# A change to a kernel

A Trainium2 kernel in raw Bass. Each change is traced through the code before it is run; then its result is given, and at the end why.

## The inputs

From the reference program:

~~~python
kernel_name = 'mk_conv_attn_hybrid_d2_conv_nhwc256_r4_748602'
~~~

The reference program's inputs, by name, type and shape:

~~~text
x: float32 [8, 16, 16, 64]
L0_conv_om_kernel: float32 [3, 3, 64, 27]
L0_conv_om_bias: float32 [27]
L0_conv_kernel: float32 [576, 64]
L0_conv_bias: float32 [1, 1, 1, 64]
L1_attn_ln_gamma: float32 [64]
L1_attn_ln_beta: float32 [64]
L1_attn_f_in_proj_w: float32 [256, 64]
L1_attn_f_conv_w: float32 [128, 1, 4]
L1_attn_f_conv_b: float32 [128]
L1_attn_f_x_proj_w: float32 [48, 128]
L1_attn_f_dt_proj_w: float32 [128, 16]
L1_attn_f_dt_proj_b: float32 [128]
L1_attn_f_A_log: float32 [128, 16]
L1_attn_f_D: float32 [128]
L1_attn_f_out_proj_w: float32 [64, 128]
L1_attn_b_in_proj_w: float32 [256, 64]
L1_attn_b_conv_w: float32 [128, 1, 4]
L1_attn_b_conv_b: float32 [128]
L1_attn_b_x_proj_w: float32 [48, 128]
L1_attn_b_dt_proj_w: float32 [128, 16]
L1_attn_b_dt_proj_b: float32 [128]
L1_attn_b_A_log: float32 [128, 16]
L1_attn_b_D: float32 [128]
L1_attn_b_out_proj_w: float32 [64, 128]
L1_ffn_W_gat: float32 [64, 16]
L1_ffn_att_src: float32 [4, 4]
L1_ffn_att_dst: float32 [4, 4]
L1_ffn_b_gat: float32 [16]
L1_ffn_ln_gamma: float32 [16]
L1_ffn_ln_beta: float32 [16]
L1_ffn_W1: float32 [4, 64, 128]
L1_ffn_b1: float32 [4, 128]
L1_ffn_W2: float32 [4, 128, 64]
L1_ffn_b2: float32 [4, 64]
L1_ffn_edge_index: int32 [2, 262144]
~~~

## The kernel

This version passes the check below. Parts that the changes do not touch are left out, as marked.

~~~python
from contextlib import ExitStack
import concourse.bass as bass
from concourse import mybir
P = 128
BATCH, HEIGHT, WIDTH, C = 8, 16, 16, 64
SEQ = HEIGHT * WIDTH
T = BATCH * SEQ
NT = T // P
K2 = 9
OM = 3 * K2
OMW = 32
DI, DS, DTR, TAPS = 128, 16, 16, 4
SEQP = SEQ + 2 * (TAPS - 1)
HALF = T // 2
EDGES = 262144
EPP = EDGES // P
LAST = T - 1
HI, LO = 32, 64
HCH = 296
CHUNKS = [(e, min(HCH, EPP - e)) for e in range(0, EPP, HCH)]
CAP = 56
W = 56
ROUNDS = CAP // 8
OMQ = 4
TPQ = NT // OMQ
POOL_TAPS = 5
NPO = T // P
W_AT = (0, 14, 28, 42, W)
# ... lines 29 to 35 stand in the diff
FOLD = C + ROW
JB = 6
J_BANK = ((0, 6, 2), (6, 12, 3), (12, 16, 0))
WMAMBA = 2 * 8 * 16
HID = 2 * C
LW = 32
BIG = 1.0e30
LEFT_COLUMN = 8 + (P // LW) * 33
LEFT_ROUND = 4 + 8 * LEFT_COLUMN
# ... lines 45 to 49 left out
AX = mybir.AxisListType.X
# ... lines 51 to 61 left out
def program(nc, a, out):
    with ExitStack() as ctx:
# ... lines 64 to 67 left out
        ps = ctx.enter_context(nc.psum_tensor("ps", [P, 8, 512], F32))
        def banks(lo, n, parts=P):
            return ps[0:parts, lo:lo + n, :].rearrange("p b n -> p (b n)")
        class Arena:
            def __init__(self, name, words):
                self.mem, self.words, self.top = sb(name, [P, words]), words, 0
            def __call__(self, n, dt=F32, parts=P):
                lo, words = self.top, n if dt != BF16 else (n + 1) // 2
                self.top += words
                assert self.top <= self.words, self.top
                v = self.mem[0:parts, lo:lo + words]
                return v if dt == F32 else v.bitcast(dt)
        ident = sb("ident", [P, P])
# ... lines 81 to 99 left out
        in_w = [sb(f"in_w{d}", [P, 2 * DI]) for d in range(2)]
        w_tap = [sb(f"w_tap{d}", [P, TAPS // 2, DI]) for d in range(2)]
        vec = [sb(f"vec{d}", [P, 3]) for d in range(2)]
        xp_w = [sb(f"xp_w{d}", [P, 96]) for d in range(2)]
        xd_w = [sb(f"xd_w{d}", [DTR, DI]) for d in range(2)]
        dt_w = [sb(f"dt_w{d}", [P, DI]) for d in range(2)]
        dp_w = [sb(f"dp_w{d}", [DTR, DI]) for d in range(2)]
# ... lines 107 to 137 left out
        dig = sb("dig", [P, 2, CAP])
        base_b = sb("base_b", [P, P], BF16)
        ell = sb("ell", [P, 2, W])
        ell_i = sb("ell_i", [P, 3, W], I32)
        src_idx = sb("src_idx", [P, W], I32)
        jslot = sb("jslot", [P, 2, W])
        pen = sb("pen", [P, NPO, W])
# ... lines 145 to 147 left out
        nleft = sb("nleft", [P, 2])
        nleft_i = sb("nleft_i", [1, 2], I32)
# ... lines 150 to 168 left out
        o_wt = [g4[:].rearrange("p h x j -> p (h x j)")[0:C, DI * d:DI * d + DI] for d in range(2)]
# ... lines 170 to 179 left out
        ar = Arena("arena", 26800)
        one_hi = ar(HI * HCH, BF16).rearrange("p (v e) -> p v e", v=HI)
        one_lo = ar(LO * HCH, BF16).rearrange("p (v e) -> p v e", v=LO)
        s_buf = [ar(K2 * SEQ).rearrange("p (k y x) -> p k y x", k=K2, x=WIDTH)]
        s_t = [ar(2 * K2 * P).rearrange("p (n q) -> p n q", n=2 * K2) for _ in range(2)]
        xk = [ar(2 * K2 * C).rearrange("p (t n) -> p t n", t=2) for _ in range(2)]
        wy = ar(NT * K2 * HEIGHT).rearrange("p (t k y) -> p t k y", t=NT, k=K2)
        wy_end = ar.top
        ar.top = 0
        src_i = ar(EPP, I32)
        dst_i = ar(EPP, I32)
        e_tmp = ar(EPP)
        e_tm2 = ar(EPP)
        e_int = ar(EPP, I32)
        x_dup = ar(NT * 2 * C).rearrange("p (t r c) -> p t r c", t=NT, r=2)
        ar.top = wy_end
        cw_b = [ar(TAPS * DI).rearrange("p (k c) -> p k c", k=TAPS) for _ in range(2)]
        om_t = s_t[1].rearrange("p n q -> p (n q)")[:, 0:TPQ * P]
        ar.top = 0
        xnt = ar(BATCH * SEQP).rearrange("p (b s) -> p b s", b=BATCH)
        x0_at = ar.top
        xs, zs, dtv, uu = ([ar(T)] for _ in range(4))
        bc3 = [ar(T, BF16) for _ in range(2)]
        wg_t = xs[0][0:HE, 0:2 * C]
        loop_at = ar.top
        da = [ar(HALF) for _ in range(2)]
        hh = [ar(HALF) for _ in range(2)]
        gg = [ar(HALF) for _ in range(2)]
        x1_at = ar.top
# ... lines 209 to 224 stand in the diff
        hid = [ar(HID * 8) for _ in range(2)]
        assert ar.top <= x0_at + 2 * T
        ar.top = x0_at + 2 * T
        a_e, b_e = (ar(HEADS * NPO * W).rearrange("p (h j w) -> p h j w", h=HEADS, j=NPO) for _ in range(2))
        eo = ar(NPO * EXP * C).rearrange("p (j e c) -> p j e c", j=NPO, e=EXP)
        assert ar.top <= x1_at
        diff_t = b_e.rearrange("p h j w -> p (h j w)")[:, 0:T // 2]
        left_p = b_e.rearrange("p h j w -> p (h j w)")[:, 0:EXP * NPO * LW].rearrange("p (x j w) -> p x j w", x=EXP, j=NPO)
        ar.top = x1_at
        left_w = ar(HEADS * NPO * LW).rearrange("p (h j w) -> p h j w", h=HEADS, j=NPO)
        assert ar.top <= x1_at + T
# ... lines 236 to 238 left out
        def chunk_exp(wc):
            return banks(2, 2)[:, 0:HEADS * NPO * wc].rearrange("p (h j w) -> p h j w", h=HEADS, j=NPO)
# ... lines 241 to 244 left out
        ar.top = x1_at + T
        prod = ar(HE * NPO * WC_MAX)
        ar.top = x1_at + 2 * T
# ... lines 248 to 251 left out
        cmp1, cmp2 = (ar(NPO * EXP * EXP).rearrange("p (j a b) -> p j a b", j=NPO, a=EXP) for _ in range(2))
        br = Arena("arena2", 10528)
        xpad = br(BATCH * (HEIGHT + 2) * (WIDTH + 2)).rearrange("p (b y x) -> p b y x", b=BATCH, x=WIDTH + 2)
        xc = br(T, parts=C).rearrange("p (b q) -> p b q", b=BATCH)
        wx = br(NT * K2 * WIDTH).rearrange("p (t k x) -> p t k x", t=NT, k=K2)
        xn2 = wx.rearrange("p t k x -> p (t k x)")[:, 0:NT * 2 * C].rearrange("p (t r c) -> p t r c", t=NT, r=2)
        s2_at = br.top
        s_buf.append(br(K2 * SEQ).rearrange("p (k y x) -> p k y x", k=K2, x=WIDTH))
        s_rows = [b.rearrange("p k y x -> p k (y x)") for b in s_buf]
# ... lines 261 to 276 stand in the diff
        tab_d = nc.dram_tensor("node_rows", [T, ROW], F32).ap()
        cnt_d = nc.dram_tensor("hist_scratch", [4, T], F32).ap()
        left_d = nc.dram_tensor("left_scratch", [1, P * (ROW + 1)], F32).ap()
        names = """x_in edge_in wconv_in gb_in wmamba_in cw_in wffn_in att_in pool_step xdup_in ident_ready const_ready dve_step act_step
            xt_ready stats_ready pair_ready var_ready std_ready gn_ready xhat_ready xhat2_ready xc_ready
            ompad_ready omt_psum omt_ready om_ready om_read off_ready abs_step wx_ready
            hat_ready s_ready s2_ready st_psum st_ready xk_psum xk_ready conv_out t1_ready
            onehot_ready onehot_used hist_ready hist_out hist_back
            ln_var ln_std res_ready res_out res_back xn_ready xn2_ready xnt_psum xnt_ready taps_ready
# ... lines 286 to 292 stand in the diff
        s = {n: sem(n) for n in names}
        block = ctx.enter_context(nc.Block())
        PRE = ("f_", "b_")
        edge_v = a["edges"].rearrange("r (p e) -> r p e", p=P)
        @block.sync
        def _(sp):
            x_tiles = a["x"].rearrange("(t p) c -> p t c", p=P)
            for r in range(2):
                sp.dma_start(x_dup[:, :, r, :], x_tiles).then_inc(s["xdup_in"], 16)
# ... lines 302 to 307 left out
            sp.dma_start(b_cv[:], a["bias"]).then_inc(s["wconv_in"], 16)
# ... lines 309 to 311 left out
            for d, pre in enumerate(PRE):
                sp.dma_start(cw_b[d], a[pre + "conv_w"].to_broadcast([P, TAPS * DI])
                             .rearrange("p (k c) -> p k c", k=TAPS)).then_inc(s["cw_in"], 16)
                for r in range(2):
                    sp.dma_start(in_w[d][C * r:C * r + C, :], a[pre + "in_w"]).then_inc(s["cw_in"], 16)
            for d, pre in enumerate(PRE):
                sp.dma_start(vec[d][:], a[pre + "vec"]).then_inc(s["wmamba_in"], 16)
                sp.dma_start(xd_w[d][:], a[pre + "xd_w"]).then_inc(s["wmamba_in"], 16)
                for r in range(3):
                    sp.dma_start(xp_w[d][:, 32 * r:32 * r + 32], a[pre + "xp_w"][:, DTR:DTR + 2 * DS]).then_inc(s["wmamba_in"], 16)
                sp.dma_start(dp_w[d][:], a[pre + "dp_w"]).then_inc(s["wmamba_in"], 16)
                sp.dma_start(neg_a[d][:], a[pre + "a_log"]).then_inc(s["wmamba_in"], 16)
                sp.dma_start(o_w[d][:, 0:C], a[pre + "o_w"]).then_inc(s["wmamba_in"], 16)
# ... lines 325 to 337 left out
            for g in range(NT // TPQ):
                sp.wait_ge(s["res_ready"], g + 1)
                sp.dma_start(res_d.rearrange("(t p) c -> p t c", p=P)[:, TPQ * g:TPQ * g + TPQ], x_tok[:, TPQ * g:TPQ * g + TPQ]).then_inc(s["res_out"], 16)
            sp.wait_ge(s["res_out"], 16 * (NT // TPQ))
            sp.wait_ge(s["xn_ready"], NT // TPQ)
            sp.dma_start(resb, res_d.rearrange("(p j) c -> p j c", p=P)).then_inc(s["res_back"], 16)
            sp.wait_ge(s["hist_ready"], 1)
# ... lines 345 to 350 left out
            sp.dma_start(last[:], tab_d[LAST:T, :].to_broadcast([P, ROW])).then_inc(s["last_in"], 16)
# ... lines 352 to 358 left out
        def _(g):
            k = Link(g, s["pool_step"])
            k(g.memset(ident[:], 0.0))
            k(g.affine_select(out=ident[:], in_=ident[:], compare_op=ALU.not_equal, fill=1.0, base=0,
                              pattern=[[-1, P]], channel_multiplier=1))
            g.sem_inc(s["ident_ready"], 1)
# ... lines 365 to 405 left out
            for i in range(NT):
# ... lines 407 to 421 left out
                elif i == 7:
                    g.wait_ge(s["wmamba_in"], WMAMBA)
                    for d in range(2):
                        g.tensor_tensor(diag_d[d][:], ident[:], vec[d][:, 2:3].to_broadcast([P, P]), ALU.mult).then_inc(s["diag_ready"], 1)
                        g.wait_ge(s["diag_ready"], d + 1)
            for d in range(2):
                g.wait_ge(s["mid_ready"], d + 1)
                g.tensor_tensor(bc3[d][0:32, :], r1[0:32, :], bc3[d][0:32, :], ALU.subtract).then_inc(s["bc_ready"], 1)
                g.wait_ge(s["dt_ready"], d + 1)
                g.tensor_tensor(uu[d], dtv[d], xs[d], ALU.mult).then_inc(s["uu_ready"], 1)
            g.wait_ge(s["bc_ready"], 2)
            for blk in range(4):
                with g.Fori(0, DS // 2) as it:
                    for e in range(2):
                        n = it * 2 + (16 * blk + e)
                        g.wait_ge(s["scan_ready"], n + 3)
                        g.wait_ge(s["c_ready"], n + 2)
                        g.wait_ge(s["g_used"], n + 1)
                        g.tensor_tensor(gg[e], hh[e], cs[e], ALU.mult).then_inc(s["g_ready"], 1)
            g.sem_inc(s["pause_step"], 1)
            g.wait_ge(s["left_known"], 1)
# ... lines 443 to 476 left out
        def _(pe):
# ... lines 478 to 540 left out
            for i in range(NT):
                pe.wait_ge(s["s_ready"], i + 1)
                pe.wait_ge(s["s2_ready"], i + 1)
                for q in range(3):
# ... lines 545 to 547 left out
                    for v in range(6):
                        t = 6 * q + v
                        m = pe.transpose(ps[:, 2 * (n % 2) + v // 4, (v % 4) * P:(v % 4) * P + P],
                                         s_rows[i % 2][:, t // 2, (t % 2) * P:(t % 2) * P + P], ident[:])
                    m.then_inc(s["st_psum"], 1)
                if i < NT - 2:
                    xk_part(4 + 2 * i)
                if i == NT - 2:
# ... lines 556 to 558 left out
                    pe.wait_ge(s["xk_ready"], 2 * NT)
                    pe.matmul(ps[0:HE, 7, 0:2 * C], w_gat[:], cent, start=True, stop=True).then_inc(s["fold_psum"], 1)
                    pe.matmul(ps[:, 7, 192:192 + HE], cent, w_gat[:], start=True, stop=True).then_inc(s["fold_psum"], 1)
                elif i == NT - 1:
# ... lines 563 to 567 left out
                if i == NT - 2:
                    pe.wait_ge(s["fold_ready"], 3)
                    pe.matmul(ps[:, 7, 192 + HE:192 + ROW], wg_t, att_blk, start=True, stop=True).then_inc(s["fold_psum"], 1)
                if i < NT - 2:
# ... lines 572 to 574 left out
            pe.wait_ge(s["own_ready"], 1)
            pe.wait_ge(s["fold_ready"], 7)
            for c in range(CAP):
                m = pe.matmul(ps[:, 7, 0:P], tri[:], own1[:, c, :], start=(c == 0), stop=(c == CAP - 1))
            m.then_inc(s["base_psum"], 1)
            conv_tail(NT - 1)
            for i in range(NT):
                if i in (0, NT - TPQ):
                    pe.wait_ge(s["xn2_ready"], 1 + (i > 0))
# ... lines 584 to 652 stand in the diff
                for q in range(2):
                    m = pe.matmul(ps[:, 6 * e + q, :], sel[:, i0].to_broadcast([96, P]),
                                  bc3[d][0:96, hf * HALF + 512 * q:hf * HALF + 512 * q + 512], start=True, stop=True)
                m.then_inc(s["b_psum"], 1)
            def rows_c(d, hf, i0, n):
                pe.wait_ge(s["c_ready"], n + 1)
                for q in range(2):
                    m = pe.matmul(ps[:, 2 + q, :], sel[:, i0].to_broadcast([96, P]),
                                  bc3[d][0:96, hf * HALF + 512 * q:hf * HALF + 512 * q + 512], start=True, stop=True)
                m.then_inc(s["c_psum"], 1)
            def add_state(n, e):
                pe.wait_ge(s["g_ready"], n + 3)
                for q in range(2):
                    m = pe.matmul(ps[:, 4 + q, :], ident[:], gg[e][:, 512 * q:512 * q + 512], start=False, stop=True, skip_group_check=True)
                m.then_inc(s["g_used"], 1)
            def first_rows(blk):
                d, hf = blk // 2, blk % 2
                pe.wait_ge(s["bc_ready"], d + 1)
                for e in range(2):
                    rows(d, hf, slice(e, e + 1), 16 * blk + e, e)
                    rows_c(d, hf, slice(DS + e, DS + e + 1), 16 * blk + e)
            pe.wait_ge(s["z_ready"], 4)
            pe.wait_ge(s["rest_ready"], 4)
            pe.wait_ge(s["diag_ready"], 2)
            first_rows(0)
            for blk in range(4):
                d, hf = blk // 2, blk % 2
                for e in range(2):
                    rows(d, hf, slice(2 + e, 3 + e), 16 * blk + 2 + e, e)
                    rows_c(d, hf, slice(DS + 2 + e, DS + 3 + e), 16 * blk + 2 + e)
                if blk:
                    pe.wait_ge(s["yg_ready"], blk)
                for q in range(2):
                    c0 = hf * HALF + 512 * q
                    pe.matmul(ps[:, 4 + q, :], diag_d[d][:], xs[d][:, c0:c0 + 512], start=True, stop=True)
# ... lines 688 to 702 left out
            def out_first(grp):
                j0, j1, bank = J_BANK[grp]
                for j in range(j0, j1, 2):
                    pe.matmul(ps[:, bank, FOLD * (j - j0):FOLD * (j - j0) + 2 * FOLD], res_t[:, j // 2, :], fold, start=(j == j0), stop=True,
                              skip_group_check=True)
                for j in range(j0, j1):
                    pe.matmul(token_out(grp, j), zs[0][:, j:T:NPO], o_w[0][:], start=False, stop=True, skip_group_check=True)
            pe.wait_ge(s["rest_t_ready"], 1)
            pe.wait_ge(s["yg_ready"], 2)
            pe.wait_ge(s["c_ready"], 4 * DS + 1)
# ... lines 713 to 716 left out
            pe.wait_ge(s["scan_ready"], 4 * DS + 1)
            out_first(2)
            pe.wait_ge(s["yg_ready"], 4)
            for grp in range(3):
                for j in range(J_BANK[grp][0], J_BANK[grp][1]):
                    m = pe.matmul(token_out(grp, j), zs[1][:, j:T:NPO], o_w[1][:], start=False, stop=True, skip_group_check=True)
# ... lines 723 to 749 left out
            for n in range(2 * EXP):
# ... lines 751 to 753 left out
                for r in range(2):
                    rr = slice(C * r, C * r + C)
# ... lines 756 to 761 left out
        def _(act):
# ... lines 763 to 768 left out
            for b in range(BATCH):
                f(xpad[C:P, b, 1:1 + HEIGHT, 0:WIDTH], ps[C:P, b // 2, (b % 2) * SEQ:(b % 2) * SEQ + SEQ].rearrange("p (y x) -> p y x", x=WIDTH),
                  ACT.Identity, scale=gnv[C:P, 1, b:b + 1], bias=gnv[C:P, 2, b:b + 1]).then_inc(s["xhat2_ready"], 1)
            act.wait_ge(s["xhat_ready"], BATCH)
            f(xc.rearrange("p b (y x) -> p b y x", x=WIDTH), xpad[0:C, :, 1:1 + HEIGHT, 1:1 + WIDTH], ACT.Copy).then_inc(s["xc_ready"], 1)
            f(pause[:, 3:4], ident[:, 0:1], ACT.Sigmoid)
            act.wait_ge(s["omt_psum"], 1)
            f(om_t, ps[:, 4, :], ACT.Copy).then_inc(s["omt_ready"], 1)
            def hats(q):
                ii = slice(TPQ * q, TPQ * q + TPQ)
                act.wait_ge(s["off_ready"], q + 1)
                f(wx[:, ii], wx[:, ii], ACT.Abs, bias=pl[:]).then_inc(s["abs_step"], 1)
                f(wy[:, ii], wy[:, ii], ACT.Abs, bias=ph[:]).then_inc(s["abs_step"], 1)
                act.wait_ge(s["abs_step"], 2 * q + 1)
                f(wx[:, ii], wx[:, ii], ACT.Relu, scale=-1.0, bias=1.0)
                act.wait_ge(s["abs_step"], 2 * q + 2)
                f(wy[:, ii], wy[:, ii], ACT.Relu, scale=-1.0, bias=1.0)
                f(msk[:, ii], om[:, ii, 2 * K2:OM], ACT.Sigmoid).then_inc(s["hat_ready"], 1)
            def xk_copy(n):
                b, tau, hf = n // 4, (n // 2) % 2, n % 2
                act.wait_ge(s["xk_psum"], n + 1)
                if b >= 2:
                    act.wait_ge(s["conv_out"], 2 * b - 2)
                f(xk[b % 2][:, tau, 288 * hf:288 * hf + 288], ps[:, 7, 0:288], ACT.Copy).then_inc(s["xk_ready"], 1)
            def ln_root(n):
                sl = slice(TPQ * (n // 2), TPQ * (n // 2) + TPQ)
                act.wait_ge(s["ln_var"], n + 1)
                f(lns[:, 4, sl], lns[:, 3, sl], ACT.Sqrt).then_inc(s["ln_std"], 1)
            for n in range(4):
                xk_copy(n)
            hats(0)
            for i in range(NT):
                if i >= 2:
                    act.wait_ge(s["conv_out"], i - 1)
                for q in range(3):
                    n = 3 * i + q
                    act.wait_ge(s["st_psum"], n + 1)
# ... lines 806 to 813 stand in the diff
                    f(wg_t, ps[0:HE, 7, 0:2 * C], ACT.Copy).then_inc(s["fold_ready"], 1)
                    for r in range(2):
                        rr, at = slice(C * r, C * r + C), FOLD * r + C
# ... lines 817 to 822 stand in the diff
                        rr, at = slice(C * r, C * r + C), FOLD * r + C + HE
                        f(fold[rr, at:at + HEADS], ps[rr, 7, 192 + HE:192 + ROW], ACT.Copy).then_inc(s["fold_ready"], 1)
                elif i == NT - 1:
                    act.wait_ge(s["fold_psum"], 5)
# ... lines 827 to 833 stand in the diff
                sl = slice(0, NT - TPQ) if part == 0 else slice(NT - TPQ, NT)
                act.wait_ge(s["xn_ready"], 3 + part)
# ... lines 836 to 841 stand in the diff
            for part in range(2):
                act.wait_ge(s["xnt_psum"], part + 1)
                bb = slice(0, 6) if part == 0 else slice(6, 8)
                for r in range(2):
                    rr = slice(C * r, C * r + C)
                    f(xnt[rr, bb, TAPS - 1 - r:TAPS - 1 - r + SEQ], ps[rr, 3 * part:3 + part, :].rearrange("p b n -> p (b n)").rearrange("p (b s) -> p b s", s=SEQ),
                      ACT.Identity, scale=gb[rr, 0:1], bias=gb[rr, 1:2]).then_inc(s["xnt_ready"], 1)
            act.wait_ge(s["wmamba_in"], WMAMBA)
            for d in range(2):
                f(neg_a[d][:], neg_a[d][:], ACT.Exp).then_inc(s["nega_ready"], 1)
            for d in range(2):
                act.wait_ge(s["nega_ready"], d + 1)
                f(neg_a[d][:], neg_a[d][:], ACT.Copy, scale=-1.0).then_inc(s["nega_ready"], 1)
            for d in range(2):
                act.wait_ge(s["dtw_psum"], 2)
                f(dt_w[d][:], ps[:, 7, DI * d:DI * d + DI], ACT.Copy).then_inc(s["dtw_ready"], 1)
            cols = [slice(HALF * hf, HALF * hf + HALF) for hf in range(2)]
# ... lines 859 to 889 stand in the diff
                act.wait_ge(s["dt_ready"], d + 1)
                act.wait_ge(s["da_zero"], 2 + d)
                lo = 1 - d
                for hf in range(2):
                    blk, c0 = 2 * d + hf, hf * HALF
                    src = dtv[d][:, c0:c0 + HALF].rearrange("p (b s) -> p b s", s=SEQ)[:, :, lo:lo + SEQ - 1]
                    with act.Fori(0, DS // 2) as it:
                        for e in range(2):
                            n = it * 2 + (16 * blk + e)
                            act.wait_ge(s["scan_ready"], n + 1)
                            f(da[e].rearrange("p (b s) -> p b s", s=SEQ)[:, :, lo:lo + SEQ - 1], src, ACT.Exp,
                              scale=neg_a[d][:, bass.ds(it * 2 + e, 1)]).then_inc(s["da_ready"], 1)
                            act.wait_ge(s["c_psum"], n + 1)
                            act.wait_ge(s["g_ready"], n + 1)
                            f(cs[e], banks(2, 2), ACT.Copy).then_inc(s["c_ready"], 1)
            f(pause[:, 3:4], ident[:, 0:1], ACT.Sqrt)
            act.wait_ge(s["ln_var"], 9)
            f(lns[:, 4, :], lns[:, 3, :], ACT.Sqrt).then_inc(s["ln_std"], 1)
            for q in range(2):
                act.wait_ge(s["vt_psum"], q + 1)
                f(vt[:, 512 * q:512 * q + 512], ps[:, 6 + q, :], ACT.Copy).then_inc(s["vt_ready"], 1)
            def hidden(n):
                h, e = n // EXP, n % EXP
                act.wait_ge(s["hid_psum"], n + 1)
                if n >= 2:
                    act.wait_ge(s["eo_psum"], n - 1)
                f(hid[n % 2], banks(6, 2), ACT.Gelu, bias=b1[:, e:e + 1]).then_inc(s["hid_ready"], 1)
                if e == 0 and h:
                    experts_read(0)
            def experts_read(h):
                act.wait_ge(s["eo_psum"], EXP * h + EXP)
                for hf in range(2):
                    j0 = 8 * h + 4 * hf
                    f(eo[:, j0:j0 + 4].rearrange("p j e c -> p (j e c)"), banks(4 * hf, 2), ACT.Copy).then_inc(s["eo_read"], 1)
            for n in range(EARLY):
                hidden(n)
            act.wait_ge(s["e_in"], 1)
            f(g1[:], g1[:], ACT.Exp).then_inc(s["exp_ready"], 1)
            f(g2[:], g2[:], ACT.Exp).then_inc(s["exp_ready"], 1)
            rounds = act.value_load(nleft_i[0:1, 0:1], min_val=0, max_val=EPP)
            with act.If(rounds > 0):
                with act.Fori(0, rounds) as r:
                    with act.Fori(0, 8 * (P // LW)) as c:
                        n = r * (8 * (P // LW)) + c
                        act.wait_ge(s["left_e"], n + 1)
                        f(g1[:], g1[:], ACT.Exp).then_inc(s["left_exp"], 1)
                        f(left_w, left_w, ACT.Exp).then_inc(s["left_exp"], 1)
            for n in range(EARLY, MIDDLE):
                hidden(n)
            for c in range(WCH):
                act.wait_ge(s["e_in"], c + 2)
# ... lines 941 to 948 stand in the diff
            act.wait_ge(s["ln_var"], 11)
            f(gate[:], gate[:], ACT.Exp).then_inc(s["ln_std"], 1)
        @block.vector
        def _(v):
            k = Link(v, s["dve_step"])
            def bc(ap, axis, n):
                shape = list(ap.unsqueeze(axis).shape)
                shape[axis] = n
                return ap.unsqueeze(axis).to_broadcast(shape)
            tt, ts, stt = v.tensor_tensor, v.tensor_scalar, v.scalar_tensor_tensor
            v.sem_inc(s["c_ready"], 1)
            v.sem_inc(s["g_ready"], 2)
            v.sem_inc(s["g_used"], 2)
            v.sem_inc(s["scan_ready"], 2)
            v.memset(pause[:], 0.0)
            for b in range(BATCH):
                if b % 2 == 0:
                    v.wait_ge(s["xt_ready"], b // 2 + 1)
                k.go(v.bn_stats(out=st6[:, b, :], in_=ps[:, b // 2, (b % 2) * SEQ:(b % 2) * SEQ + SEQ]))
# ... lines 968 to 977 left out
            k(tt(gnv[:, 0, :], gnm[:, :, 1], gnv[:, 0, :], ALU.subtract))
# ... lines 979 to 983 left out
            for b in range(BATCH):
                ts(xpad[0:C, b, 1:1 + HEIGHT, 1:1 + WIDTH], ps[0:C, b // 2, (b % 2) * SEQ:(b % 2) * SEQ + SEQ].rearrange("p (y x) -> p y x", x=WIDTH),
                   gnm[0:C, b, 0:1], gnv[0:C, 1, b:b + 1], ALU.subtract, ALU.mult).then_inc(s["xhat_ready"], 1)
            k(ts(pi_tmp[:, 0:1], iota_pi[:], 4, None, ALU.arith_shift_right))
# ... lines 988 to 993 left out
            k.go(stt(out=keys[:, 0:EPP], in0=dst_i, scalar=float(T), in1=src_i, op0=ALU.mult, op1=ALU.add))
# ... lines 995 to 998 left out
            def offsets(q):
                ii = slice(TPQ * q, TPQ * q + TPQ)
                for i2 in range(2):
                    jj = slice(TPQ * q + i2, TPQ * q + TPQ, 2)
# ... lines 1003 to 1005 left out
            def masks(q):
                ii = slice(TPQ * q, TPQ * q + TPQ)
# ... lines 1008 to 1012 left out
            k(ts(e_int, dst_i, 6, None, ALU.arith_shift_right))
# ... lines 1014 to 1017 left out
            k(stt(out=e_tm2, in0=dst_i, scalar=float(T), in1=e_tmp, op0=ALU.is_lt, op1=ALU.mult))
            k(stt(out=keys[:, 0:EPP], in0=keys[:, 0:EPP], scalar=1.0, in1=e_tm2, op0=ALU.add, op1=ALU.mult))
# ... lines 1020 to 1072 left out
            def extract(r):
                k(v.max(out=comp[:, 8 * r:8 * r + 8], in_=keys[:, 0:EPP]))
                k.go(v.match_replace(out=keys[:, 0:EPP], in_to_replace=comp[:, 8 * r:8 * r + 8], in_values=keys[:, 0:EPP], imm_value=0.0))
            def taps(i):
                if i >= 2:
                    v.wait_ge(s["st_psum"], 3 * i - 3)
                kk = slice(0, K2 - POOL_TAPS)
# ... lines 1080 to 1109 left out
            k(ts(int_a[:, 0, :], key_i[:], 15, None, ALU.arith_shift_right))
            k(v.tensor_copy(owner[:], int_a[:, 0, :]))
            k(v.tensor_copy(owner_b[:], owner[:]))
            k(ts(int_a[:, 0, :], key_i[:], 4, 127, ALU.arith_shift_right, ALU.bitwise_and))
            k(ts(dig[:, 0, :], int_a[:, 0, :], 1.0, None, ALU.add))
            k(ts(int_a[:, 1, :], key_i[:], 11, 15, ALU.arith_shift_right, ALU.bitwise_and))
# ... lines 1116 to 1118 left out
            k(tt(same[:, 1:CAP], owner[:, 1:CAP], owner[:, 0:CAP - 1], ALU.is_equal))
            k(v.tensor_tensor_scan(run[:], same[:], same[:], 0.0, ALU.mult, ALU.add))
            v.wait_ge(s["xk_psum"], 2 * NT)
            tt(own1, bc(iota_n[:], 1, CAP), bc(owner_b[:], 2, P), ALU.is_equal).then_inc(s["own_ready"], 1)
            conv_sum(NT - 3)
            ln_second(2)
            v.wait_ge(s["onehot_used"], len(CHUNKS))
            v.tensor_copy(hist_s[:], ps[:, 4, 0:LO]).then_inc(s["hist_ready"], 1)
            for r in range(2):
                rr = slice(C * r, C * r + C)
                k(v.memset(xnt[rr, :, 0:TAPS - 1 - r], 0.0))
                m = v.memset(xnt[rr, :, TAPS - 1 - r + SEQ:SEQP], 0.0)
                if r:
                    m.then_inc(s["da_zero"], 1)
                else:
                    k(m)
            conv_sum(NT - 2)
            ln_end(2)
            v.wait_ge(s["own_ready"], 1)
            v.wait_ge(s["base_psum"], 1)
            k(ts(base_b[:], ps[:, 7, 0:P], float(P), None, ALU.min))
            v.sem_inc(s["base_read"], 1)
            k(tt(look, own1, bc(base_b[:], 1, CAP), ALU.mult))
            conv_sum(NT - 1)
            v.wait_ge(s["t1_ready"], NT)
            ln_first(3)
# ... lines 1145 to 1162 stand in the diff
            k(ts(ell_i[:, 2, :], ell_i[:, 0, :], 15, None, ALU.bitwise_and))
            k(ts(jslot[:, 1, :], ell[:, 0, :], 1.0, 0.0, ALU.subtract, ALU.max))
            k(ts(jslot[:, 0, :], ell[:, 0, :], 0.5, -100.0, ALU.is_lt, ALU.mult))
            k(tt(jslot[:, 0, :], jslot[:, 0, :], ell_i[:, 2, :], ALU.add))
# ... lines 1167 to 1191 stand in the diff
                v.memset(da[1].rearrange("p (b s) -> p b s", s=SEQ)[:, :, first:first + 1], 0.0).then_inc(s["da_zero"], 1)
            def scan_state(blk, n, e):
                d, c0 = blk // 2, (blk % 2) * HALF
                b = banks(6 * e, 2)
                v.wait_ge(s["b_psum"], n + 1)
                tt(b, uu[d][:, c0:c0 + HALF], b, ALU.mult).then_inc(s["b_made"], 1)
                v.wait_ge(s["da_ready"], n + 1)
                v.wait_ge(s["g_ready"], n + 1)
                v.wait_ge(s["b_made"], n + 1)
# ... lines 1201 to 1203 left out
                v.tensor_tensor_scan(o, x0, x1, 0.0, ALU.mult, ALU.add).then_inc(s["scan_ready"], 1)
            def gated(blk):
                d, c0 = blk // 2, (blk % 2) * HALF
                v.wait_ge(s["g_used"], 16 * blk + 18)
                tt(zs[d][:, c0:c0 + HALF], zs[d][:, c0:c0 + HALF], banks(4, 2), ALU.mult).then_inc(s["yg_ready"], 1)
            v.wait_ge(s["dt_ready"], 2)
            v.wait_ge(s["uu_ready"], 1)
            no_decay(0)
            for blk in range(4):
                if blk == 2:
                    v.wait_ge(s["uu_ready"], 2)
                    v.wait_ge(s["scan_ready"], 34)
# ... lines 1216 to 1226 left out
            k(tt(b2_rest, b2[0:64, :], b2_part[0:64, :], ALU.subtract))
            k(v.tensor_copy(b2_part[0:64, :], b2_rest))
            tt(b2_part[0:32, :], b2_rest[0:32, :], b2_part[0:32, :], ALU.subtract).then_inc(s["b2_ready"], 1)
# ... lines 1230 to 1245 left out
            for grp, (j0, j1, bank) in enumerate(J_BANK):
                for j in range(j0, j1):
                    ts(v_tok[:, j, :], tokens(grp)[:, j - j0, 0:C], mv16[:, j, 0:1], lns[:, 5, j:j + 1], ALU.subtract, ALU.mult).then_inc(s["v_ready"], 1)
# ... lines 1249 to 1255 left out
            k(v.tensor_reduce(out=adst[:].rearrange("p h j -> p j h"), in_=atmp[:].rearrange("p j (h x) -> p j h x", h=HEADS), axis=AX, op=ALU.add))
            adst_p = ps[:, 3, 0:HEADS * NPO].rearrange("p (h j) -> p h j", h=HEADS)
            k(v.tensor_copy(adst_p, adst[:]))
            k(tt(a_e, bc(pen[:], 1, HEADS), bc(adst_p, 3, W), ALU.add))
# ... lines 1260 to 1288 left out
            def left_edges(n, c, at):
# ... lines 1290 to 1304 left out
                for q in range(P // LW):
# ... lines 1306 to 1318 left out
                    tt(flat(left_w), flat(left_w), bc(mc2, 2, LW), ALU.subtract).then_inc(s["left_e"], 1)
# ... lines 1320 to 1343 left out
            for c in range(WCH):
# ... lines 1345 to 1355 left out
                tt(flat(e_w), flat(e_w), bc(mc2, 2, wc), ALU.subtract).then_inc(s["e_in"], 1)
# ... lines 1357 to 1384 left out
            tt(gate[:], sc[:], bc(gs[:, 0, :], 2, EXP), ALU.subtract).then_inc(s["ln_var"], 1)
# ... lines 1386 to 1441 left out
~~~

## The check

Each version is built for the chip and then run in the instruction-level simulator with its race detector on. The run must end, and the outputs must be finite and agree with the reference within bounds. A version can fail by a data race, a semaphore race, a deadlock, NaN or inf, wrong values, a read of memory that it has not written, or a refusal by the build. The simulator fills memory that was never written with NaN and refuses most reads of bytes that still belong to an earlier tile.

## Change 1, to the kernel above

~~~diff
--- before.py
+++ after.py
@@ -29,7 +29,7 @@
 WCH = len(W_AT) - 1
 WC_MAX = max(b - a for a, b in zip(W_AT, W_AT[1:]))
 DVE_NODES = 11
-EARLY, MIDDLE = 3, 6
+EARLY, MIDDLE = 2, 5
 HEADS, EXP = 4, 4
 HE = HEADS * EXP
 ROW = HE + HEADS
@@ -209,16 +209,16 @@
         for x in (xs, zs, dtv, uu):
             x.append(ar(T))
         ar.top = loop_at
-        sp_t = ar(T)
-        sp_c = ar(T)
+        sp_ln = [ar(T)]
+        sp_c = [ar(T)]
         r1 = ar(T, parts=64)
-        ar.top = x0_at + 2 * T
-        pay = ar(CAP * 2 * W, BF16).rearrange("p (c h w) -> p c h w", c=CAP, h=2)
         ar.top = (HI + LO) * HCH // 2 - CAP * P // 2
         look = ar(CAP * P, BF16).rearrange("p (c q) -> p c q", c=CAP)
-        slot1 = look.rearrange("p c q -> p (c q)")[:, 0:CAP * W].rearrange("p (c w) -> p c w", c=CAP)
-        key_tmp = look.rearrange("p c q -> p (c q)")[:, CAP * W:CAP * W + EPP + CAP]
         assert ar.top == (HI + LO) * HCH // 2
+        ar.top = x1_at
+        pay = ar(CAP * 2 * W, BF16).rearrange("p (c h w) -> p c h w", c=CAP, h=2)
+        slot1 = ar(CAP * W, BF16).rearrange("p (c w) -> p c w", c=CAP)
+        key_tmp = ar(EPP + CAP, BF16)
         ar.top = 0
         vt = ar(T // 2)
         v_tok, d_tok = (ar(NT * C).rearrange("p (t c) -> p t c", t=NT) for _ in range(2))
@@ -261,16 +261,19 @@
         br.top = 0
         own1 = br(CAP * P, BF16).rearrange("p (c q) -> p c q", c=CAP)
         own_end = br.top
+        br.top = s2_at - 512
+        sp_ln.append(br(T))
+        sp_c.append(br(T))
+        assert br.top <= br.words
         br.top = 0
         cs = [br(HALF) for _ in range(2)]
-        res_t = br(NPO // 2 * P).rearrange("p (a q) -> p a q", q=P)
-        assert br.top <= own_end
         br.top = 0
         b2_rest = br(EXP * C, parts=64)
         b2_part = br(EXP * C, BF16, parts=96)
         br.top = own_end
         resb = br(NPO * C).rearrange("p (j c) -> p j c", j=NPO)
         nb = br(W * ROW).rearrange("p (w r) -> p w r", w=W)
+        res_t = nb.rearrange("p w r -> p (w r)")[:, 0:NPO // 2 * P].rearrange("p (a q) -> p a q", q=P)
         t2 = br(NPO * C).rearrange("p (j c) -> p j c", j=NPO)
         nb_t = br(ROW * WC_MAX)
         res_d = nc.dram_tensor("res_scratch", [T, C], F32).ap()
@@ -286,7 +289,7 @@
             xs_psum xs_ready z_psum z_ready dbc_psum hi_ready rest_ready mid_ready bc_ready dt_psum
             dtw_psum dtw_ready sp_relu sp_abs sp_exp sp_ln dt_ready uu_ready nega_ready diag_ready
             own_ready base_psum base_read pay_ready ell_psum idx_ready left_psum left_count left_known
-            ell_read b_psum b_made c_psum da_ready scan_ready c_ready g_ready g_used da_zero yg_ready
+            ell_read look_read b_psum b_made c_psum da_ready scan_ready c_ready g_ready g_used da_zero yg_ready
             fold_in fold_const fold_psum fold_ready rest_t_psum rest_t_ready b2_ready t2_psum stats2 t2_ready v_ready vt_psum vt_ready h_psum h_ready tab_out last_in nb_in0 nb_in1 nb_in2 nb_in3 e_in exp_ready
             hid_psum hid_ready eo_psum eo_read gate_ready
             left_step pause_step left_idx_ready left_row_in left_out left_in left_e left_exp out_ready out2_ready out_done""".split()
@@ -584,69 +587,75 @@
                 m = pe.transpose(ps[:, i // 4, (i % 4) * P:(i % 4) * P + P], xn2[:, i].rearrange("p r c -> p (r c)"), ident[:])
                 if i in (NT - TPQ - 1, NT - 1):
                     m.then_inc(s["xnt_psum"], 1)
+            pe.wait_ge(s["base_read"], 1)
+            pe.wait_ge(s["wmamba_in"], WMAMBA)
+            for d in range(2):
+                pe.matmul(ps[:, 7, DI * d:DI * d + DI], xd_w[d][:], dp_w[d][:], start=True, stop=True).then_inc(s["dtw_psum"], 1)
             pe.wait_ge(s["xnt_ready"], 4)
             pe.wait_ge(s["taps_ready"], 4)
-            pe.wait_ge(s["wmamba_in"], WMAMBA)
-            pe.wait_ge(s["base_read"], 1)
-            for d in range(2):
-                pe.matmul(ps[:, 7, DI * d:DI * d + DI], xd_w[d][:], dp_w[d][:], start=True, stop=True).then_inc(s["dtw_psum"], 1)
             def project_x(d):
                 for hf in range(2):
                     if d:
                         pe.wait_ge(s["rest_ready"], hf + 1)
+                        if hf:
+                            pe.wait_ge(s["ell_read"], 1)
                     for q in (2 * hf, 2 * hf + 1):
                         for j in range(TAPS // 2):
                             shift = 2 * j if d == 0 else TAPS + 1 - 2 * j
-                            m = pe.matmul(ps[:, q, :], w_tap[d][:, j, :], xnt[:, 2 * q:2 * q + 2, shift:shift + SEQ],
+                            m = pe.matmul(ps[:, 4 * d + q, :], w_tap[d][:, j, :], xnt[:, 2 * q:2 * q + 2, shift:shift + SEQ],
                                           start=(j == 0), stop=(j == TAPS // 2 - 1))
                     m.then_inc(s["xs_psum"], 1)
+                    if d == 0 and hf == 0:
+                        pe.wait_ge(s["res_back"], 16)
+                        pe.wait_ge(s["hist_ready"], 1)
+                        for a2 in range(NPO // 2):
+                            m = pe.transpose(ps[:, 4 + a2 // 4, P * (a2 % 4):P * (a2 % 4) + P],
+                                             resb[:, 2 * a2:2 * a2 + 2, :].rearrange("p j c -> p (j c)"), ident[:])
+                        m.then_inc(s["rest_t_psum"], 1)
             def project_z(d):
                 for hf in range(2):
-                    if d == 0 and hf == 0:
-                        pe.wait_ge(s["rest_t_ready"], 1)
-                    if d == 0 and hf:
-                        pe.wait_ge(s["ell_read"], 1)
+                    if d == 0:
+                        pe.wait_ge(s["rest_ready"], 2 + hf + 1)
+                    else:
                         pe.wait_ge(s["left_known"], 1)
-                    if d:
                         pe.wait_ge(s["sp_abs"], 2 + hf + 1)
                         pe.wait_ge(s["sp_relu"], 2 + hf + 1)
                     for q in (2 * hf, 2 * hf + 1):
-                        m = pe.matmul(ps[:, 4 + q, :], in_w[d][0:C, DI:2 * DI], xnt[0:C, 2 * q:2 * q + 2, TAPS - 1:TAPS - 1 + SEQ],
+                        m = pe.matmul(ps[:, 4 * d + q, :], in_w[d][0:C, DI:2 * DI], xnt[0:C, 2 * q:2 * q + 2, TAPS - 1:TAPS - 1 + SEQ],
                                       start=True, stop=True)
                     m.then_inc(s["z_psum"], 1)
             def project_bc_dt(d):
                 for hf in range(2):
                     pe.wait_ge(s["xs_ready"], 2 * d + hf + 1)
+                    if d:
+                        pe.wait_ge(s["sp_abs"], hf + 1)
+                        pe.wait_ge(s["sp_relu"], hf + 1)
+                    else:
+                        pe.wait_ge(s["rest_t_ready"], 1)
                     for q in (2 * hf, 2 * hf + 1):
-                        m = pe.matmul(ps[0:96, q, :], xp_w[d][:], xs[d][:, 512 * q:512 * q + 512], start=True, stop=True)
+                        m = pe.matmul(ps[0:96, 4 - 4 * d + q, :], xp_w[d][:], xs[d][:, 512 * q:512 * q + 512], start=True, stop=True)
                     m.then_inc(s["dbc_psum"], 1)
                 for hf in range(2):
-                    if d == 0:
-                        pe.wait_ge(s["z_ready"], hf + 1)
-                    else:
-                        pe.wait_ge(s["sp_abs"], hf + 1)
-                        pe.wait_ge(s["sp_relu"], hf + 1)
                     for q in (2 * hf, 2 * hf + 1):
-                        m = pe.matmul(ps[:, 4 + q, :], dt_w[d][:], xs[d][:, 512 * q:512 * q + 512], start=True, stop=True)
+                        m = pe.matmul(ps[:, 4 * d + q, :], dt_w[d][:], xs[d][:, 512 * q:512 * q + 512], start=True, stop=True)
                     m.then_inc(s["dt_psum"], 1)
             project_x(0)
+            pe.wait_ge(s["hist_ready"], 1)
+            pe.wait_ge(s["dtw_ready"], 2)
+            project_bc_dt(0)
+            pe.wait_ge(s["rest_ready"], 2)
             pe.wait_ge(s["pay_ready"], 1)
             for c in range(CAP):
                 m = pe.matmul(ps[:, 6, 0:2 * W], own1[:, c, :], pay[:, c, :, :].rearrange("p h w -> p (h w)"),
                               start=(c == 0), stop=(c == CAP - 1))
             m.then_inc(s["ell_psum"], 1)
-            pe.wait_ge(s["left_count"], 1)
-            pe.wait_ge(s["dtw_ready"], 2)
-            pe.transpose(ps[0:1, 7, 256:256 + P], nleft[:, 0:1], ident[:]).then_inc(s["left_psum"], 1)
-            pe.wait_ge(s["hist_ready"], 1)
-            pe.wait_ge(s["res_back"], 16)
-            for a2 in range(NPO // 2):
-                m = pe.transpose(ps[:, 4 + a2 // 4, P * (a2 % 4):P * (a2 % 4) + P], resb[:, 2 * a2:2 * a2 + 2, :].rearrange("p j c -> p (j c)"), ident[:])
-            m.then_inc(s["rest_t_psum"], 1)
-            project_z(0)
-            project_bc_dt(0)
             project_x(1)
             project_bc_dt(1)
+            project_z(0)
+            pe.wait_ge(s["left_count"], 1)
+            pe.wait_ge(s["sp_abs"], 3)
+            pe.wait_ge(s["sp_relu"], 3)
+            pe.transpose(ps[0:1, 4, 0:P], nleft[:, 0:1], ident[:]).then_inc(s["left_psum"], 1)
             project_z(1)
             def rows(d, hf, i0, n, e):
                 pe.wait_ge(s["scan_ready"], n + 1)
@@ -806,8 +815,7 @@
                     f(s_t[i % 2][:, 6 * q:6 * q + 6, :].rearrange("p n q -> p (n q)"), banks(2 * (n % 2), 2)[:, 0:6 * P], ACT.Copy).then_inc(s["st_ready"], 1)
                 if i < NT - 2:
                     xk_copy(4 + 2 * i)
-                    xk_copy(5 + 2 * i)
-                if i in (2, 4, 6):
+                if i in (3, 5, 7):
                     hats(i // 2)
                 if i == NT - 2:
                     act.wait_ge(s["fold_psum"], 2)
@@ -817,6 +825,8 @@
                         f(fold[rr, at:at + HE], ps[rr, 7, 192:192 + HE], ACT.Copy).then_inc(s["fold_ready"], 1)
                 if i >= 6 and i % 2 == 0:
                     ln_root(i // 2 - 3)
+                if i < NT - 2:
+                    xk_copy(5 + 2 * i)
                 if i == NT - 2:
                     act.wait_ge(s["fold_psum"], 3)
                     for r in range(2):
@@ -827,7 +837,6 @@
                     for d in range(2):
                         f(o_w[d][:, C:FOLD], ps[:, 7, 256 + 32 * d:256 + 32 * d + ROW], ACT.Copy).then_inc(s["fold_ready"], 1)
             ln_root(5)
-            ln_root(6)
             act.wait_ge(s["s_ready"], NT)
             act.wait_ge(s["s2_ready"], NT)
             for part in range(2):
@@ -836,6 +845,7 @@
                 f(xn2[:, sl, 0, :], x_tok[:, sl], ACT.Copy)
                 f(xn2[:, sl, 1, :], x_tok[:, sl], ACT.Copy).then_inc(s["xn2_ready"], 1)
                 if part == 0:
+                    ln_root(6)
                     ln_root(7)
             act.wait_ge(s["gb_in"], 32)
             act.wait_ge(s["da_zero"], 1)
@@ -859,31 +869,28 @@
             def silu_z(d):
                 for hf in range(2):
                     act.wait_ge(s["z_psum"], 2 * d + hf + 1)
-                    f(zs[d][:, cols[hf]], banks(4 + 2 * hf, 2), ACT.Silu).then_inc(s["z_ready"], 1)
+                    f(zs[d][:, cols[hf]], banks(4 * d + 2 * hf, 2), ACT.Silu).then_inc(s["z_ready"], 1)
             for d in range(2):
                 for hf in range(2):
                     act.wait_ge(s["xs_psum"], 2 * d + hf + 1)
-                    f(xs[d][:, cols[hf]], banks(2 * hf, 2), ACT.Silu, bias=vec[d][:, 0:1]).then_inc(s["xs_ready"], 1)
-                if d == 0:
-                    act.wait_ge(s["rest_t_psum"], 1)
-                    f(res_t.rearrange("p a q -> p (a q)"), banks(4, 2), ACT.Copy).then_inc(s["rest_t_ready"], 1)
-                    silu_z(d)
+                    f(xs[d][:, cols[hf]], banks(4 * d + 2 * hf, 2), ACT.Silu, bias=vec[d][:, 0:1]).then_inc(s["xs_ready"], 1)
+                    if d == 0 and hf == 0:
+                        act.wait_ge(s["look_read"], 1)
+                        act.wait_ge(s["rest_t_psum"], 1)
+                        f(res_t.rearrange("p a q -> p (a q)"), banks(4, 2), ACT.Copy).then_inc(s["rest_t_ready"], 1)
                 for hf in range(2):
                     act.wait_ge(s["dbc_psum"], 2 * d + hf + 1)
-                    f(bc3[d][0:96, cols[hf]], banks(2 * hf, 2, 96), ACT.Copy).then_inc(s["hi_ready"], 1)
-                if d:
-                    act.wait_ge(s["dt_ready"], d)
+                    f(bc3[d][0:96, cols[hf]], banks(4 - 4 * d + 2 * hf, 2, 96), ACT.Copy).then_inc(s["hi_ready"], 1)
                 for hf in range(2):
                     act.wait_ge(s["dt_psum"], 2 * d + hf + 1)
                     if d == 0:
-                        f(dtv[d][:, cols[hf]], banks(4 + 2 * hf, 2), ACT.Relu, bias=vec[d][:, 1:2]).then_inc(s["sp_relu"], 1)
-                    f(sp_t[:, cols[hf]], banks(4 + 2 * hf, 2), ACT.Abs, bias=vec[d][:, 1:2]).then_inc(s["sp_abs"], 1)
+                        f(dtv[d][:, cols[hf]], banks(2 * hf, 2), ACT.Relu, bias=vec[d][:, 1:2]).then_inc(s["sp_relu"], 1)
+                    f(uu[d][:, cols[hf]], banks(4 * d + 2 * hf, 2), ACT.Abs, bias=vec[d][:, 1:2]).then_inc(s["sp_abs"], 1)
                 act.wait_ge(s["sp_abs"], 2 * d + 2)
-                f(sp_t, sp_t, ACT.Exp, scale=-1.0).then_inc(s["sp_exp"], 1)
+                f(uu[d], uu[d], ACT.Exp, scale=-1.0).then_inc(s["sp_exp"], 1)
                 act.wait_ge(s["sp_exp"], d + 1)
-                f(uu[d], sp_t, ACT.Ln, bias=1.0).then_inc(s["sp_ln"], 1)
-                act.wait_ge(s["rest_ready"], 2 * d + 2)
-                f(bc3[d][0:64, :], r1, ACT.Copy).then_inc(s["mid_ready"], 1)
+                f(sp_ln[d], uu[d], ACT.Ln, bias=1.0).then_inc(s["sp_ln"], 1)
+            silu_z(0)
             silu_z(1)
             act.wait_ge(s["nega_ready"], 4)
             for d in range(2):
@@ -941,8 +948,8 @@
                 f(g1[:], g1[:], ACT.Exp).then_inc(s["exp_ready"], 1)
                 e_w = chunk_weights(W_AT[c + 1] - W_AT[c])
                 f(chunk_exp(W_AT[c + 1] - W_AT[c]), e_w, ACT.Exp).then_inc(s["exp_ready"], 1)
-            for n in range(MIDDLE, 2 * EXP):
-                hidden(n)
+                if MIDDLE + c < 2 * EXP:
+                    hidden(MIDDLE + c)
             experts_read(1)
             act.wait_ge(s["ln_var"], 10)
             f(gs[:, 4, :], gs[:, 3, :], ACT.Sqrt).then_inc(s["ln_std"], 1)
@@ -1145,18 +1152,32 @@
             ln_second(3)
             ln_end(3)
             k(v.tensor_reduce(out=slot[:], in_=look, axis=AX, op=ALU.add))
+            v.sem_inc(s["look_read"], 1)
             k(tt(slot[:], slot[:], run[:], ALU.add))
             k(tt(slot1, bc(iota_n[:, 0:W], 1, CAP), bc(slot[:], 2, W), ALU.is_equal))
             k(tt(pay[:, :, 0, :], slot1, bc(dig[:, 0, :], 2, W), ALU.mult))
             tt(pay[:, :, 1, :], slot1, bc(dig[:, 1, :], 2, W), ALU.mult).then_inc(s["pay_ready"], 1)
+            def rests(d):
+                for hf in range(2):
+                    cols = slice(HALF * hf, HALF * hf + HALF)
+                    v.wait_ge(s["hi_ready"], 2 * d + hf + 1)
+                    tt(r1[:, cols], banks(4 - 4 * d + 2 * hf, 2, 64), bc3[d][0:64, cols], ALU.subtract).then_inc(s["rest_ready"], 1)
+                v.wait_ge(s["rest_ready"], 2 * d + 2)
+                v.tensor_copy(bc3[d][0:64, :], r1).then_inc(s["mid_ready"], 1)
+            def softplus_low(d):
+                v.wait_ge(s["sp_exp"], d + 1)
+                k(ts(sp_c[d], uu[d], 1.0, 1.0, ALU.add, ALU.subtract))
+                k(tt(sp_c[d], uu[d], sp_c[d], ALU.subtract))
+            def softplus_sum(d):
+                v.wait_ge(s["sp_ln"], d + 1)
+                k(tt(sp_c[d], sp_c[d], sp_ln[d], ALU.add))
+                v.wait_ge(s["sp_relu"], 2 * d + 2)
+                tt(dtv[d], dtv[d], sp_c[d], ALU.add).then_inc(s["dt_ready"], 1)
+            rests(0)
             k(stt(out=comp, in0=slot[:], scalar=float(W) - 0.5, in1=comp, op0=ALU.is_gt, op1=ALU.mult))
             ts(key_tmp, keys[:], 0.5, 0.0, ALU.is_gt, ALU.add, accum_out=nleft[:, 0:1]).then_inc(s["left_count"], 1)
             v.wait_ge(s["ell_psum"], 1)
             v.tensor_copy(ell[:].rearrange("p h w -> p (h w)"), ps[:, 6, 0:2 * W]).then_inc(s["ell_read"], 1)
-            v.wait_ge(s["left_psum"], 1)
-            k(v.reduce_max(nleft[0:1, 1:2], ps[0:1, 7, 256:256 + P], AX))
-            k(ts(nleft_i[0:1, 1:2], nleft[0:1, 1:2], 7.0, None, ALU.add))
-            ts(nleft_i[0:1, 0:1], nleft_i[0:1, 1:2], 3, None, ALU.arith_shift_right).then_inc(s["left_known"], 1)
             v.wait_ge(s["ell_read"], 1)
             k(v.tensor_copy(ell_i[:, 0, :], ell[:, 1, :]))
             k(ts(ell_i[:, 1, :], ell_i[:, 0, :], 4, None, ALU.arith_shift_right))
@@ -1167,25 +1188,20 @@
             stt(out=src_idx[:], in0=jslot[:, 1, :], scalar=16.0, in1=ell_i[:, 1, :], op0=ALU.mult, op1=ALU.add).then_inc(s["idx_ready"], 1)
             k(tt(pen[:], bc(jslot[:, 0, :], 1, NPO), bc(iota_j[:], 2, W), ALU.is_equal))
             k(ts(pen[:], pen[:], 1.0, BIG, ALU.subtract, ALU.mult))
-            for d in range(2):
-                for hf in range(2):
-                    cols = slice(HALF * hf, HALF * hf + HALF)
-                    v.wait_ge(s["hi_ready"], 2 * d + hf + 1)
-                    tt(r1[:, cols], banks(2 * hf, 2, 64), bc3[d][0:64, cols], ALU.subtract).then_inc(s["rest_ready"], 1)
-                if d:
-                    for hf in range(2):
-                        cols = slice(HALF * hf, HALF * hf + HALF)
-                        v.wait_ge(s["sp_abs"], 2 * d + hf + 1)
-                        ts(dtv[d][:, cols], banks(4 + 2 * hf, 2), vec[d][:, 1:2], 0.0, ALU.add, ALU.max).then_inc(s["sp_relu"], 1)
-                v.wait_ge(s["sp_exp"], d + 1)
-                k(ts(sp_c, sp_t, 1.0, 1.0, ALU.add, ALU.subtract))
-                k(tt(sp_c, sp_t, sp_c, ALU.subtract))
-                v.wait_ge(s["sp_ln"], d + 1)
-                k(tt(sp_c, sp_c, uu[d], ALU.add))
-                v.wait_ge(s["sp_relu"], 2 * d + 2)
-                tt(dtv[d], dtv[d], sp_c, ALU.add).then_inc(s["dt_ready"], 1)
-                if d == 0:
-                    v.wait_ge(s["bc_ready"], 1)
+            softplus_low(0)
+            softplus_sum(0)
+            v.wait_ge(s["bc_ready"], 1)
+            rests(1)
+            for hf in range(2):
+                cols = slice(HALF * hf, HALF * hf + HALF)
+                v.wait_ge(s["sp_abs"], 2 + hf + 1)
+                ts(dtv[1][:, cols], banks(4 + 2 * hf, 2), vec[1][:, 1:2], 0.0, ALU.add, ALU.max).then_inc(s["sp_relu"], 1)
+            v.wait_ge(s["left_psum"], 1)
+            k(v.reduce_max(nleft[0:1, 1:2], ps[0:1, 4, 0:P], AX))
+            k(ts(nleft_i[0:1, 1:2], nleft[0:1, 1:2], 7.0, None, ALU.add))
+            ts(nleft_i[0:1, 0:1], nleft_i[0:1, 1:2], 3, None, ALU.arith_shift_right).then_inc(s["left_known"], 1)
+            softplus_low(1)
+            softplus_sum(1)
             def no_decay(d):
                 first = 0 if d == 0 else SEQ - 1
                 k(v.memset(da[0].rearrange("p (b s) -> p b s", s=SEQ)[:, :, first:first + 1], 0.0))
~~~

### Trace

1. The diff in order.
- `EARLY, MIDDLE` goes from 3, 6 to 2, 5 (ACT `hidden` order).
- `sp_t` goes. `sp_ln`, `sp_c` become lists. `pay`, `slot1`, `key_tmp` move to `x1_at`.
- Arena2 gets `sp_ln[1]`, `sp_c[1]` at `s2_at - 512`. `res_t` moves into `nb`.
- New semaphore `look_read`.
- PE: dtw matmuls earlier, residual transposes inside `project_x(0)`, banks split by `4 * d`, ell matmul after `project_bc_dt(0)`, `left` transpose to bank 4.
- ACT: `hats` at i = 3, 5, 7. `xk_copy(5 + 2i)` after `ln_root`. `ln_root(6)` later. Softplus in `uu[d]`. Both `silu_z` last.
- ACT tail: `hidden(MIDDLE + c)` inside the chunk loop.
- DVE: `look_read`, `rests`, `softplus_low`, `softplus_sum`, `left_known` later.

2. Arena addresses in words. `xnt` 0-2096, `xs[0]` to 4144, `zs[0]` to 6192, `dtv[0]` to 8240, `uu[0]` to 10288, `bc3` to 12336, `da` to 14384, `hh` to 16432, `gg` to 18480. From `x1_at` = 18480: `xs[1]` to 20528, `zs[1]` to 22576, `dtv[1]` to 24624, `uu[1]` to 26672. `look` is 10624-14208. New: `pay` 18480-21616, `slot1` to 23184, `key_tmp` (2104 bf16, 1052 words) to 24236. Everything is below 26800.

3. Do the moved scratch tiles hit live conv data? The older tenants are `s_t` 16512-21120, `xk` to 23424, `wy` to 25728. DVE writes `slot1` only after `conv_sum(NT - 1)` and `t1_ready` NT. The last conv needs all copies, tap products and `xk`, so their readers are finished.

4. Who overwrites them next? `xs[1]` follows `xs_psum` 3, which PE posts after the ell matmuls that read `pay`; matmuls complete in program order by the Trainium skill's TensorE page. `zs[1]` follows later. `dtv[1]` overlaps `slot1` and `key_tmp`, but DVE itself writes it, after several `k` steps and `ell_read` on a FIFO engine. ACT's `uu[1]` starts at 24624, beyond 24236. Closed.

5. `look` overlaps both `bc3` tiles and `sp_ln[0]` (12336-14384). ACT could write `bc3[0]` while DVE reduces `look`. ACT executes `act.wait_ge(s["look_read"], 1)` before the first `bc3` copy, and `v.sem_inc(s["look_read"], 1)` stands after the linked reduce. That wait closes it. DVE needs nothing from this later ACT code before posting it.

6. Arena2: `s2_at` = 2592 + 2048 + 2304 = 6944. `sp_ln[1]` is 6432-8480, `sp_c[1]` is 8480-10528, exactly `br.words`, so the assert holds at equality. `own1` is 0-3584, `resb` to 4608, `nb` to 5728, `res_t` 4608-5632 (1024 of 1120 words), `t2` to 6752, `nb_t` to 7032. `res_t` lands on the end of `xc` and on `xn2`; ACT writes after `rest_t_psum`, behind the PE transposes of `xn2`. `sp_ln[1]` covers the end of `xn2` and the start of `s_buf[1]`, equally finished. `res_t` must survive until `out_first`. The gather into `nb` takes rows of `tab_d`, which depend on those outputs; its issuing lines are left out. `resb` is disjoint from `res_t`.

7. PSUM for d = 0. `project_x(0)` fills banks 0-3 after `xnt_ready` 4. The residual transposes go to 4 and 5 after `hist_ready`; conv readers are past, because the final `xn2_ready` follows `ln_end(3)`. B and C rows take 4, 5 after `rest_t_ready`, then 6, 7 after `dtw_ready` 2. Dt takes 0-3 after `xs_ready` 2. ACT reads `banks(4 - 4 * d + 2 * hf, 2)` and `banks(2 * hf, 2)`, matching.

8. Ell writes bank 6 after `rest_ready` 2; that DVE read itself followed ACT's `hi_ready`. `project_x(1)` writes 4, 5 after `rest_ready` 1 and 6, 7 after `rest_ready` 2 plus `ell_read`. Its rows use 0, 1 after `sp_abs` 1 and `sp_relu` 1, then 2, 3 after 2 and 2. Dt for d = 1 uses 4-7 after `xs_ready` 4.

9. `project_z(0)` uses 0-3 after `rest_ready` 3 and 4. The count transpose uses bank 4 after `sp_abs` 3 and `sp_relu` 3, both readers of 4, 5. `project_z(1)` waits `left_known`, then 4 and 4 for banks 6, 7. The scan starts after `z_ready` 4. No bank × quadrant is shared without order.

10. Is there a cycle around the count? DVE posts `rest_ready` 4, then `sp_relu` 3 and 4, and only then waits `left_psum`. Before the count transpose PE waits for `rest_ready` 4, `sp_relu` 3 and `left_count`, posted earlier, and for ACT's `sp_abs` 3. ACT reaches `sp_abs` 4 without z. DVE then finds `sp_exp` 2. No cycle.

11. Softplus: `uu[0]` is read by Ln on ACT and by `softplus_low`; Pool overwrites it after `dt_ready` 1, which follows `sp_ln` 1. `r1` is reused after `bc_ready` 1. `sp_relu` gets two ACT increments, then two DVE ones gated by `sp_abs` 3 and 4, so a wait for 2 has only one meaning. The arithmetic max(x,0) + log part is unchanged.

12. `hats(1)` at i = 3 serves tiles 4-7. ACT needs `st_psum` 12, `conv_out` 2 and `xk_psum` 11 first, all posted by PE in its loop turns up to 3. The DVE loop interleaving is left out; the printed waits make no cycle. `ln_root(0)` at i = 6 now precedes `xk_copy(17)`; tiles 0-3 need only copies up to 7. At i = 12, `ln_root(3)` concerns tiles 4-7. `ln_root(6)` serves group 3, and `ln_first(3)` comes after `ln_end(2)`, the `xn_ready` 3 that ACT now awaits first.

13. ACT tail: `hidden` 0-1, 2-4, then 5, 6, 7 at c = 0, 1, 2; c = 3 adds none. All eight run once in order. `hidden(4)` still carries `experts_read(0)`, and `eo_psum` 4 needs only `hid_ready` 4. Hidden values use banks 6, 7, chunk exponents 2, 3. Some PE waits of that loop are left out; none printed depends on chunk completion.

14. The riskiest new access is ACT's early `bc3[0]` write over `look`, closed by `look_read`. The next is the bank 4 transpose, closed by `sp_abs` and `sp_relu` 3. Residual risk sits in left-out loop interleavings. The forecast is a pass.

Verdict before the run: it passes the check (chance of passing: 82 in 100).

### Result

The version passed the check. It also gave the right result on a Trainium2 chip.

## Why change 1 passed

A near version produced NaN or inf:

~~~text
NonfiniteError: arena2 has 22 nan elements, 0.13427734375%
~~~

From that version to this one:

~~~diff
--- before.py
+++ after.py
@@ -268,6 +268,4 @@
         br.top = 0
         cs = [br(HALF) for _ in range(2)]
-        res_t = br(NPO // 2 * P).rearrange("p (a q) -> p a q", q=P)
-        assert br.top <= own_end
         br.top = 0
         b2_rest = br(EXP * C, parts=64)
@@ -276,4 +274,5 @@
         resb = br(NPO * C).rearrange("p (j c) -> p j c", j=NPO)
         nb = br(W * ROW).rearrange("p (w r) -> p w r", w=W)
+        res_t = nb.rearrange("p w r -> p (w r)")[:, 0:NPO // 2 * P].rearrange("p (a q) -> p a q", q=P)
         t2 = br(NPO * C).rearrange("p (j c) -> p j c", j=NPO)
         nb_t = br(ROW * WC_MAX)
~~~

The place most easily broken is the home of `res_t`. The diff puts the residual transposes inside `project_x(0)`, and `project_bc_dt(0)` waits for `rest_t_ready`, so ACT's copy into `res_t` always finishes before the payload matmuls read `own1[:, c, :]`. In the old order the transposes stood after those matmuls, and `rest_t_psum` protected `own1`.

`own1` fills arena2 words 0-3584. The line `res_t = nb.rearrange(...)` places the tile at 4608-5632, outside it.

In the near version `res_t` follows the two `cs` tiles: words 2048-3072, which are `own1` slices c = 32 to 47. The PE then reads fp32 residual words as bf16, and low halves can carry NaN patterns. The message fits: 22 of 128 x 128 = 16384 elements is 0.13427734375 percent, the size of one `own1[:, c, :]` operand. The operand is inferred from that size; the message names only `arena2`. The rule comes from the code: the tile's bytes must be free from its new, earlier write until its last read. `look_read` does not help there, since it marks only the end of DVE's reduce of `look`.

The trace in hindsight. The forecast was right. Step 6 came closest to deciding it: its ranges, `own1` 0-3584 and `res_t` 4608-5632, recount correctly and are disjoint. It tested `res_t` against `xc`, `xn2`, the gather and `resb`, and never said that the copy now precedes the payload matmuls' read of `own1`. Step 14 ranked the `bc3[0]` write over `look` first; that wait is real, but the near version shows the other danger.

Steps 6, 7, 12 and 13 leaned partly on left-out lines (the gather, the layer-norm helpers, the DVE interleaving, the PE tail). The pass settles for this run in the simulator that none deadlocks or races; the chip run gave the right result.

To carry over. When a change issues a copy earlier than the matmuls it used to follow, compute the word range of its destination and compare it with every operand those matmuls still have to read, not only with the older tenants.
